# A change to a kernel

A Trainium2 kernel in Tile for eight cores. Each change is traced through the code before it is run; then its result is given, and at the end why.

## The inputs

From the reference program:

~~~python
kernel_name = 'mk_adaln_d1_jaxref_r8_b4ba29'
~~~

The reference program's inputs, by name, type and shape, before any split over the cores:

~~~text
L0_attn_u: bfloat16 [1, 2048, 128]
L0_attn_log_A: bfloat16 [128]
L0_attn_W_B: bfloat16 [128, 128]
L0_attn_b_B: bfloat16 [128]
L0_attn_W_C: bfloat16 [128, 128]
L0_attn_b_C: bfloat16 [128]
L0_attn_W_D: bfloat16 [128, 128]
L0_attn_b_D: bfloat16 [128]
L0_attn_log_dt: bfloat16 [1]
L0_ffn_router_w: bfloat16 [160, 128]
L0_ffn_expert_bias: bfloat16 [160]
L0_ffn_w_gate: bfloat16 [160, 64, 128]
L0_ffn_w_down: bfloat16 [160, 128, 64]
L0_ffn_w_gate_shared: bfloat16 [64, 128]
L0_ffn_w_down_shared: bfloat16 [128, 64]
L0_c: bfloat16 [1, 128]
L0_wmod: bfloat16 [128, 768]
~~~

## The kernel

This version passes the check below.

~~~python
import numpy as np
import concourse.bass as bass
from concourse import mybir
BF = mybir.dt.bfloat16
F32 = mybir.dt.float32
AF = mybir.ActivationFunctionType
ALU = mybir.AluOpType
RG = [list(range(8))]
EPS = 1e-5
SHARD = ("core_a", "core_b", "hbm")
def input_shard_spec():
    return {"L0_attn_u": (None, SHARD, None), "L0_ffn_w_gate": (None, SHARD, None)}
def bc(ap, n):
    return ap.unsqueeze(1).broadcast_to([ap.shape[0], n, ap.shape[1]])
def carry_table():
    t = np.zeros((8, 16), np.float32)
    for c in range(8):
        for j in range(8):
            t[c, j] = 256 * max(c - 1 - j, 0)
            t[c, 8 + j] = 1.0 if j < c else 0.0
    return np.ascontiguousarray(np.broadcast_to(t[:, None, :], (8, 128, 16))).reshape(8 * 128, 16)
def kernel(tc, ins, outs):
    nc = tc.nc
    table = nc.inline_tensor(carry_table(), name="carry_table")
    with (
        tc.sbuf_pool(name="w", bufs=1) as w,
        tc.sbuf_pool(name="hp", bufs=7) as hp,
        tc.psum_pool(name="ap", bufs=1) as accp,
        tc.manual_schedule(),
    ):
        body(tc, nc, ins, outs[0], table, w, hp, accp)
def body(tc, nc, ins, out, table, w, hp, accp):
    V, S, T, G, D = nc.vector, nc.scalar, nc.tensor, nc.gpsimd, nc.sync
    WG, WD = ins["L0_ffn_w_gate"], ins["L0_ffn_w_down"]
    al = w.tile([128, 8, 1], F32, name="al")
    wgT = [w.tile([128, 8, 2, 128], BF, name="wgT%d" % k) for k in range(4)]
    rem = w.tile([128, 8, 4, 128], BF, name="rem")
    S.preload_act_table_set("natural_log_exp_and_others")
    pid = S.partition_id()
    x = w.tile([128, 2, 128], BF, name="x")
    D.dma_start(out=x[:], in_=ins["L0_attn_u"][0].rearrange("(p j) d -> p j d", j=2))
    cols = w.tile([128, 5], BF, name="cols")
    D.dma_start(out=cols[:, 0:1], in_=ins["L0_c"][0:1, :].rearrange("a d -> d a"))
    wmod = w.tile([128, 768], BF, name="wmod")
    D.dma_start(out=wmod[:], in_=ins["L0_wmod"][:, :])
    wB = w.tile([128, 128], BF, name="wB")
    D.dma_start(out=wB[:], in_=ins["L0_attn_W_B"][:, :])
    wC = w.tile([128, 128], BF, name="wC")
    D.dma_start(out=wC[:], in_=ins["L0_attn_W_C"][:, :])
    wD = w.tile([128, 128], BF, name="wD")
    D.dma_start(out=wD[:], in_=ins["L0_attn_W_D"][:, :])
    wgl = w.tile([128, 10, 128], BF, name="wgl")
    D.dma_start(out=wgl[:, 0:8, :], in_=WG[0:128])
    wd = w.tile([128, 128, 64], BF, name="wd")
    cuts = [5 * q for q in range(8)] + [40 + 8 * q for q in range(12)]
    for a, b in zip(cuts, cuts[1:]):
        D.dma_start(out=wd[:, a:b, :], in_=WD[0:128, a:b, :])
    D.dma_start(out=wgl[:, 8:10, :], in_=WG[128:160].rearrange("e (g s) h -> (e g) s h", s=2))
    ctab = w.tile([128, 16], F32, name="ctab")
    S.dma_start(out=ctab[:], in_=table[bass.ds(pid * 128, 128), :])
    rows = w.tile([1, 320], BF, name="rows")
    identf = w.tile([128, 128], F32, name="identf")
    G.memset(identf[:], 0.0)
    G.affine_select(out=identf[:], in_=identf[:], compare_op=ALU.not_equal, fill=1.0, base=0,
                    pattern=[[-1, 128]], channel_multiplier=1)
    G.dma_start(out=cols[:, 2:3], in_=ins["L0_attn_log_A"][:].unsqueeze(1))
    G.dma_start(out=cols[:, 1:2], in_=ins["L0_attn_log_dt"][:].unsqueeze(0).broadcast_to([128, 1]))
    G.dma_start(out=rows[0:1, 0:128], in_=ins["L0_attn_b_B"][:].unsqueeze(0))
    G.dma_start(out=rows[0:1, 160:320], in_=ins["L0_ffn_expert_bias"][:].unsqueeze(0))
    G.dma_start(out=cols[:, 3:4], in_=ins["L0_attn_b_C"][:].unsqueeze(1))
    G.dma_start(out=cols[:, 4:5], in_=ins["L0_attn_b_D"][:].unsqueeze(1))
    iota = w.tile([128, 256], F32, name="iota")
    G.iota(iota[:], pattern=[[1, 256]], base=1, channel_multiplier=0, allow_small_or_imprecise_dtypes=True)
    rw = w.tile([80, 2, 128], BF, name="rw")
    G.dma_start(out=rw[:], in_=ins["L0_ffn_router_w"][:, :].rearrange("(p j) h -> p j h", j=2))
    wgs = w.tile([64, 128], BF, name="wgs")
    G.dma_start(out=wgs[:], in_=ins["L0_ffn_w_gate_shared"][:, :])
    wds = w.tile([128, 64], BF, name="wds")
    G.dma_start(out=wds[:], in_=ins["L0_ffn_w_down_shared"][:, :])
    onesb = w.tile([128, 256], BF, name="onesb")
    V.memset(onesb[:], 1.0)
    eps = w.tile([128, 1], F32, name="eps")
    V.memset(eps[:], EPS)
    onesf = w.tile([128, 128], F32, name="onesf")
    V.memset(onesf[:], 1.0)
    identb = w.tile([128, 128], BF, name="identb")
    V.tensor_copy(out=identb[:], in_=identf[:])
    y = [accp.tile([128, 128], F32, tag="AB"[j], name="y%d" % j) for j in range(2)]
    def stats(src, tag):
        st = w.tile([128, 2, 6], F32, name="st" + tag)
        mv = w.tile([128, 2, 2], F32, name="mv" + tag)
        for j in range(2):
            V.bn_stats(out=st[:, j, :], in_=src[j])
        for j in range(2):
            V.bn_aggr(out=mv[:, j, :], in_=st[:, j, :])
        rs = w.tile([128, 2], F32, name="rs" + tag)
        S.activation(rs[:], mv[:, :, 1], AF.Ln, bias=eps[:])
        S.activation(rs[:], rs[:], AF.Exp, scale=-0.5)
        return mv, rs
    def normalize(src, dst, mv, rs, tag):
        nm = w.tile([128, 1], F32, name="nm" + tag)
        V.scalar_tensor_tensor(out=nm[:], in0=mv[:, 1, 0:1], scalar=-1.0, in1=rs[:, 1:2], op0=ALU.mult, op1=ALU.mult)
        S.activation(dst[1][:], src[1], AF.Identity, bias=nm[:], scale=rs[:, 1:2])
        V.tensor_scalar(out=dst[0][:], in0=src[0], scalar1=mv[:, 0, 0:1], scalar2=rs[:, 0:1],
                        op0=ALU.subtract, op1=ALU.mult)
    early = tc.collective(replica_groups=RG, shared_outs=[al[:], rem[:]] + [t[:] for t in wgT], sems=6)
    cc = early.__enter__()
    with tc.psum_pool(name="pp", bufs=1) as pp:
        warm = pp.tile([128, 128], F32, tag="p5", name="warm")
        def keep_warm(n):
            for _ in range(n):
                T.matmul(warm[:], lhsT=onesb[:, 0:128], rhs=onesb[:, 0:128], start=True, stop=True)
        keep_warm(27)
        silf = w.tile([128, 1], F32, name="silf")
        S.activation(silf[:], cols[:, 0:1], AF.Exp, scale=-1.0)
        mv1, rs1 = stats([x[:, 0, :], x[:, 1, :]], "1")
        V.tensor_scalar(out=silf[:], in0=silf[:], scalar1=1.0, scalar2=None, op0=ALU.add)
        V.reciprocal(out=silf[:], in_=silf[:])
        sil = w.tile([128, 2], BF, name="sil")
        V.tensor_tensor(out=sil[:, 0:1], in0=silf[:], in1=cols[:, 0:1], op=ALU.mult)
        V.scalar_tensor_tensor(out=sil[:, 1:2], in0=silf[:], scalar=cols[:, 0:1], in1=sil[:, 0:1],
                               op0=ALU.mult, op1=ALU.subtract)
        xn = [w.tile([128, 128], F32, name="xn%d" % j) for j in range(2)]
        normalize([x[:, 0, :], x[:, 1, :]], xn, mv1, rs1, "1")
        modp = pp.tile([128, 6, 2], F32, tag="p0", name="modp")
        for k in range(6):
            T.matmul(modp[:, k, :], lhsT=wmod[:, k * 128:(k + 1) * 128], rhs=sil[:], start=True, stop=True)
        mod = w.tile([128, 6], F32, name="mod")
        V.tensor_reduce(out=mod[:], in_=modp[:], axis=mybir.AxisListType.X, op=ALU.add)
        sa, ca, ga, sb, cb, gb = (mod[:, k:k + 1] for k in range(6))
        V.tensor_scalar(out=mod[:, 1::3], in0=mod[:, 1::3], scalar1=1.0, scalar2=None, op0=ALU.add)
        wbt = pp.tile([128, 128], BF, tag="p1", name="wbt")
        T.transpose(wbt[:], wB[:], identb[:])
        wBT = w.tile([128, 128], BF, name="wBT")
        S.copy(out=wBT[:], in_=wbt[:])
        tx = []
        for j in range(2):
            tx.append(pp.tile([128, 128], F32, tag="p%d" % (2 + j), name="tx"))
            T.transpose(tx[j][:], xn[j][:], identf[:])
        dtA = w.tile([128, 2], F32, name="dtA")
        S.activation(dtA[:], cols[:, 1:3], AF.Exp)
        hT = w.tile([128, 256], BF, name="hT")
        V.tensor_scalar(out=hT[:, 0::2], in0=tx[0][:], scalar1=ca, scalar2=sa, op0=ALU.mult, op1=ALU.add)
        S.activation(hT[:, 1::2], tx[1][:], AF.Identity, bias=sa, scale=ca)
        nega = w.tile([128, 1], F32, name="nega")
        V.scalar_tensor_tensor(out=nega[:], in0=dtA[:, 0:1], scalar=-1.0, in1=dtA[:, 1:2], op0=ALU.mult, op1=ALU.mult)
        abar = w.tile([128, 1], F32, name="abar")
        S.activation(abar[:], nega[:], AF.Exp)
        keep_warm(2)
        bu = pp.tile([128, 256], F32, tag="p4", name="bu")
        T.matmul(bu[:], lhsT=rows[0:1, 0:128], rhs=onesb[0:1, :], start=True, stop=False)
        T.matmul(bu[:], lhsT=wBT[:], rhs=hT[:], start=False, stop=True)
        sg = w.tile([128, 2], F32, name="sg")
        gab = mod[:, 2::3]
        V.tensor_scalar(out=sg[:], in0=gab, scalar1=0.0, scalar2=2.0, op0=ALU.is_ge, op1=ALU.mult)
        V.scalar_tensor_tensor(out=gab, in0=gab, scalar=-1.0, in1=gab, op0=ALU.mult, op1=ALU.max)
        V.tensor_scalar(out=gab, in0=gab, scalar1=0.25, scalar2=None, op0=ALU.max)
        V.scalar_tensor_tensor(out=gab, in0=sg[:], scalar=-1.0, in1=gab, op0=ALU.add, op1=ALU.mult)
        bsum = w.tile([128, 1], F32, name="bsum")
        G.tensor_tensor(out=bsum[:], in0=cols[:, 3:4], in1=cols[:, 4:5], op=ALU.add)
        diag = w.tile([128, 128], F32, name="diag")
        G.tensor_scalar(out=diag[:], in0=identf[:], scalar1=bsum[:], scalar2=ga, op0=ALU.mult, op1=ALU.mult)
        xs = w.tile([128, 256], F32, name="xs")
        V.tensor_tensor_scan(out=xs[:], data0=abar[:].broadcast_to([128, 256]), data1=bu[:], initial=0.0,
                             op0=ALU.mult, op1=ALU.add)
        inc = cc.remote_dma_broadcast_einops(al[:], xs[:, 255:256], remote_sem=cc.sems[0], repeat="R p f -> S p R f")
        wT = w.tile([128, 8, 128], BF, name="wT")
        rT = w.tile([128, 4, 128], BF, name="rT")
        def flip(tag, k0):
            tp = pp.tile([128, 4, 128], BF, tag=tag, name="tp")
            for k in range(4):
                T.transpose(tp[:, k, :], wgl[:, k0 + k, :], identb[:])
            S.copy(out=wT[:, k0:k0 + 4, :], in_=tp[:])
        def send(k):
            return cc.remote_dma_broadcast_einops(
                wgT[k][:].rearrange("p r s e -> p r (s e)"), wT[:, 2 * k:2 * k + 2, :].rearrange("p s e -> p (s e)"),
                remote_sem=cc.sems[1 + k], repeat="R p f -> S p R f")
        wCs = w.tile([128, 128], F32, name="wCs")
        V.tensor_scalar(out=wCs[:], in0=wC[:], scalar1=ga, scalar2=dtA[:, 0:1], op0=ALU.mult, op1=ALU.mult)
        wDs = w.tile([128, 128], BF, name="wDs")
        V.tensor_scalar(out=wDs[:], in0=wD[:], scalar1=ga, scalar2=None, op0=ALU.mult)
        apow = w.tile([128, 256], F32, name="apow")
        coef = w.tile([128, 8], F32, name="coef")
        S.activation(apow[:], iota[:], AF.Exp, scale=nega[:])
        S.activation(coef[:], ctab[:, 0:8], AF.Exp, scale=nega[:])
        V.tensor_tensor(out=coef[:], in0=coef[:], in1=ctab[:, 8:16], op=ALU.mult)
        for j in range(2):
            T.matmul(y[j][:], lhsT=identb[:], rhs=x[:, j, :], start=True, stop=False)
        flip("p0", 0)
        flip("p4", 4)
        incs = [send(0), send(1)]
        tcf = pp.tile([128, 128], F32, tag="p2", name="tcf")
        T.transpose(tcf[:], wCs[:], identf[:])
        tdb = pp.tile([128, 128], BF, tag="p3", name="tdb")
        T.transpose(tdb[:], wDs[:], identb[:])
        wCT = w.tile([128, 128], F32, name="wCT")
        V.tensor_copy(out=wCT[:], in_=tcf[:])
        wDT = w.tile([128, 128], BF, name="wDT")
        V.tensor_copy(out=wDT[:], in_=tdb[:])
        for j in range(2):
            T.matmul(y[j][:], lhsT=onesf[:], rhs=diag[:], start=False, stop=False)
        for j in range(2):
            T.matmul(y[j][:], lhsT=xs[:, j::2], rhs=wCT[:], start=False, stop=False)
            T.matmul(y[j][:], lhsT=hT[:, j::2], rhs=wDT[:], start=False, stop=False)
        gbi = w.tile([128, 1], F32, name="gbi")
        V.reciprocal(out=gbi[:], in_=gb)
        dgs = w.tile([128, 2, 128], F32, name="dgs")
        G.tensor_scalar(out=dgs[:, 0, :], in0=identf[:], scalar1=gb, scalar2=None, op0=ALU.mult)
        G.tensor_scalar(out=dgs[:, 1, :], in0=identf[:], scalar1=gbi[:], scalar2=None, op0=ALU.mult)
        cc.wait_inc(cc.sems[0], inc, acquire=[al[:]])
        carry = w.tile([128, 1], F32, name="carry")
        cj = w.tile([128, 8], F32, name="cj")
        V.scalar_tensor_tensor(out=cj[:], in0=al[:, :, 0], scalar=1.0, in1=coef[:], op0=ALU.mult, op1=ALU.mult,
                               accum_out=carry[:])
        wcc = w.tile([128, 128], F32, name="wcc")
        V.tensor_scalar(out=wcc[:], in0=wCT[:], scalar1=carry[:], scalar2=None, op0=ALU.mult)
        for j in range(2):
            T.matmul(y[j][:], lhsT=apow[:, j::2], rhs=wcc[:], start=False, stop=True)
        ts = pp.tile([128, 512], BF, tag="p1", name="ts")
        for j in range(2):
            T.transpose(ts[:, 192 + 80 * j:272 + 80 * j], rw[:, j, :], identb[0:80, 0:80])
        T.transpose(ts[:, 0:64], wgs[:], identb[0:64, 0:64])
        T.transpose(ts[0:64, 64:192], wds[:], identb[:])
        wgsT = w.tile([128, 64], BF, name="wgsT")
        S.copy(out=wgsT[:], in_=ts[:, 0:64])
        wdsT = w.tile([64, 128], BF, name="wdsT")
        S.copy(out=wdsT[:], in_=ts[0:64, 64:192])
        mv2, rs2 = stats([y[0][:], y[1][:]], "2")
        gbp = pp.tile([128, 2, 128], F32, tag="p0", name="gbp")
        T.matmul(gbp[:].rearrange("p a b -> p (a b)"), lhsT=onesf[:], rhs=dgs[:].rearrange("p a b -> p (a b)"),
                 start=True, stop=True)
        keep_warm(8)
        rwT = w.tile([128, 160], F32, name="rwT")
        V.tensor_copy(out=rwT[:].rearrange("h (p j) -> h j p", j=2), in_=ts[:, 192:352].rearrange("h (j p) -> h j p", j=2))
        xn2 = [w.tile([128, 128], F32, name="xn2%d" % j) for j in range(2)]
        normalize([y[0][:], y[1][:]], xn2, mv2, rs2, "2")
        S.preload_act_table_set("sigmoid_and_others")
        h2f = w.tile([128, 256], F32, name="h2f")
        tx2 = []
        for j in range(2):
            tx2.append(pp.tile([128, 128], F32, tag="p%d" % (2 + j), name="tx2"))
            T.transpose(tx2[j][:], xn2[j][:], identf[:])
        for j in range(2):
            V.tensor_scalar(out=h2f[:, j * 128:(j + 1) * 128], in0=tx2[j][:], scalar1=cb, scalar2=sb,
                            op0=ALU.mult, op1=ALU.add)
        h2 = w.tile([128, 256], BF, name="h2")
        V.tensor_copy(out=h2[:], in_=h2f[:])
        lg = pp.tile([128, 2, 160], F32, tag="p5", name="lg")
        T.matmul(lg[:], lhsT=onesb[0:1, 0:128], rhs=bc(rows[0:1, 160:320], 2), start=True, stop=False)
        for j in range(2):
            T.matmul(lg[:, j, :], lhsT=h2f[:, j * 128:(j + 1) * 128], rhs=rwT[:], start=False, stop=(j == 1))
        pr = w.tile([128, 2, 160], F32, name="pr")
        S.activation(pr[:], lg[:], AF.Sigmoid)
        S.preload_act_table_set("silu_and_others")
        gbr = w.tile([128, 2, 128], F32, name="gbr")
        x1g = w.tile([128, 2, 128], F32, name="x1g")
        V.tensor_copy(out=gbr[:], in_=gbp[:])
        for j in range(2):
            V.tensor_tensor(out=x1g[:, j, :], in0=y[j][:], in1=gbr[:, 1, :], op=ALU.mult)
        for k in range(2):
            cc.wait_inc(cc.sems[1 + k], incs[k], acquire=[wgT[k][:]])
    with tc.psum_pool(name="zp", bufs=3, reuse_waits="tile") as zp:
        xa = w.tile([128, 8, 2, 128], BF, name="xa")
        groups = []
        for k in range(3):
            for q in range(4):
                tiles = [(wgT[k][:, r, s, :], wd[:, :, 8 * r + 2 * k + s]) for r in (2 * q, 2 * q + 1) for s in range(2)]
                groups.append((tiles, 0, 2, 0))
        for j in range(2):
            for q in range(2):
                tiles = [(wgT[3][:, r, s, :], wd[:, :, 8 * r + 6 + s]) for r in range(4 * q, 4 * q + 4) for s in range(2)]
                groups.append((tiles, j, j + 1, 0))
            for q in range(2):
                tiles = [(rem[:, r, s, :], rem[:, r, 2 + s, :]) for r in range(4 * q, 4 * q + 4) for s in range(2)]
                groups.append((tiles, j, j + 1, 1))
        n = len(groups)
        h1s, hws = {}, {}
        facc = {}
        cT = w.tile([128, 2, 256], BF, name="cT")
        def up(g):
            tiles, a, b, m = groups[g]
            z = zp.tile([128, 1024], F32, tag="z", name="z")
            wdt = 128 * (b - a)
            for k, (lhsT, _) in enumerate(tiles):
                T.matmul(z[:, k * wdt:(k + 1) * wdt], lhsT=lhsT, rhs=h2[:, a * 128:b * 128], start=True, stop=True)
            h1s[g] = hp.tile([128, 1024], BF, name="h1")
            S.activation(h1s[g][:], z[:], AF.Silu)
        def gate(g):
            tiles, a, b, m = groups[g]
            hws[g] = hp.tile([128, 1024], BF, name="hw")
            shape = "p (k t) -> p k t"
            V.tensor_tensor(out=hws[g][:].rearrange(shape, k=len(tiles)), in0=h1s[g][:].rearrange(shape, k=len(tiles)),
                            in1=bc(cT[:, m, a * 128:b * 128], len(tiles)), op=ALU.mult)
        def down(g):
            tiles, a, b, m = groups[g]
            for k, (_, rhs) in enumerate(tiles):
                for j in range(a, b):
                    c0 = (k * (b - a) + j - a) * 128
                    last = k == len(tiles) - 1 and g == (15 if j == 0 else 19)
                    T.matmul(facc[j][:], lhsT=hws[g][:, c0:c0 + 128], rhs=rhs, start=False, stop=last)
        zs = zp.tile([64, 256], F32, tag="z", name="zs")
        T.matmul(zs[:], lhsT=wgsT[:], rhs=h2[:], start=True, stop=True)
        hs = w.tile([64, 256], BF, name="hs")
        S.activation(hs[:], zs[:], AF.Silu)
        facc[0] = accp.tile([128, 128], F32, tag="A", name="facc0")
        T.matmul(facc[0][:], lhsT=identf[:], rhs=x1g[:, 0, :], start=True, stop=False)
        up(0)
        wdrl = w.tile([128, 32, 8], BF, name="wdrl")
        S.dma_start(out=wdrl[:], in_=WD[128:160, :, bass.ds(pid * 8, 8)].rearrange("e h i -> h e i"))
        up(1)
        up(2)
        T.matmul(facc[0][:], lhsT=hs[:, 0:128], rhs=wdsT[:], start=False, stop=False)
        mx = w.tile([128, 2, 8], F32, name="mx")
        zap = w.tile([128, 2, 160], F32, name="zap")
        for j in range(2):
            V.max(out=mx[:, j, :], in_=pr[:, j, :])
        for j in range(2):
            V.match_replace(out=zap[:, j, :], in_to_replace=mx[:, j, :], in_values=pr[:, j, :], imm_value=0.0)
        ssum = w.tile([128, 2], F32, name="ssum")
        V.tensor_reduce(out=ssum[:], in_=mx[:], axis=mybir.AxisListType.X, op=ALU.add)
        V.tensor_scalar(out=ssum[:], in0=ssum[:], scalar1=1e-9, scalar2=0.4, op0=ALU.add, op1=ALU.mult)
        tw = w.tile([128, 2, 160], F32, name="tw")
        V.tensor_tensor(out=tw[:, :, 0:128], in0=pr[:, :, 0:128], in1=zap[:, :, 0:128], op=ALU.subtract)
        G.tensor_tensor(out=tw[:, :, 128:160], in0=pr[:, :, 128:160], in1=zap[:, :, 128:160], op=ALU.subtract)
        V.reciprocal(out=ssum[:], in_=ssum[:])
        cx = w.tile([128, 2, 128], BF, name="cx")
        cxr = w.tile([128, 2, 32, 4], BF, name="cxr")
        ctp = accp.tile([128, 2, 128], BF, tag="B", name="ctp")
        for j in range(2):
            V.tensor_scalar(out=cx[:, j, :], in0=tw[:, j, 0:128], scalar1=ssum[:, j:j + 1], scalar2=None, op0=ALU.mult)
            T.transpose(ctp[:, j, :], cx[:, j, :], identb[:])
        V.tensor_copy(out=cT[:, 0, :], in_=ctp[:].rearrange("e j p -> e (j p)"))
        for j in range(2):
            G.tensor_scalar(out=cxr[:, j], in0=tw[:, j, 128:160].unsqueeze(2).broadcast_to([128, 32, 4]),
                            scalar1=ssum[:, j:j + 1], scalar2=None, op0=ALU.mult)
        incs += [send(2), send(3)]
        wdrp = w.tile([128, 2, 32, 4], BF, name="wdrp")
        G.tensor_copy(out=wdrp[:], in_=wdrl[:].rearrange("h e (g s) -> h s e g", s=2))
        facc[1] = accp.tile([128, 128], F32, tag="B", name="facc1")
        up(3)
        T.matmul(facc[1][:], lhsT=identf[:], rhs=x1g[:, 1, :], start=True, stop=False)
        T.matmul(facc[1][:], lhsT=hs[:, 128:256], rhs=wdsT[:], start=False, stop=False)
        ob = [w.tile([128, 128], BF, name="ob%d" % j) for j in range(2)]
        def finish(j):
            V.tensor_tensor(out=ob[j][:], in0=facc[j][:], in1=gbr[:, 0, :], op=ALU.mult)
            return cx2.remote_dma_broadcast_einops(xa[:, :, j, :], ob[j][:], remote_sem=cx2.sems[j], repeat="R p f -> S p R f")
        for g in range(n):
            if g == 4:
                tp2 = zp.tile([128, 4, 128], BF, tag="z", name="tp2")
                for k in range(2):
                    T.transpose(tp2[:, k, :], wgl[:, 8 + k, :], identb[:])
                for k in range(2):
                    T.transpose(tp2[:, 2 + k, :], wdrp[:, k, :, :].rearrange("h e g -> h (e g)"), identb[:])
                V.tensor_copy(out=rT[:], in_=tp2[:])
                incr = cc.remote_dma_broadcast_einops(
                    rem[:].rearrange("p r s e -> p r (s e)"), rT[:].rearrange("p s e -> p (s e)"), remote_sem=cc.sems[5],
                    repeat="R p f -> S p R f")
                for k in (2, 3):
                    cc.wait_inc(cc.sems[1 + k], incs[k], acquire=[wgT[k][:]])
                cc.wait_inc(cc.sems[5], incr, acquire=[rem[:]])
                early.__exit__(None, None, None)
            if g + 4 < n:
                up(g + 4)
            gate(g)
            if g == 8:
                ctr = zp.tile([128, 2, 128], BF, tag="z", name="ctr")
                for j in range(2):
                    T.transpose(ctr[:, j, :], cxr[:, j].rearrange("t e g -> t (e g)"), identb[:])
                V.tensor_copy(out=cT[:, 1, :], in_=ctr[:].rearrange("e j p -> e (j p)"))
            down(g)
            if g == 16:
                late = tc.collective(replica_groups=RG, shared_outs=[xa[:]], sems=2)
                cx2 = late.__enter__()
            if g == 17:
                inc2 = [finish(0)]
        inc2.append(finish(1))
        for j in range(2):
            cx2.wait_inc(cx2.sems[j], inc2[j], acquire=[xa[:, :, j, :]])
        late.__exit__(None, None, None)
        D.dma_start(out=out[0].rearrange("(r p j) d -> p r (j d)", r=8, p=128), in_=xa[:].rearrange("p r j d -> p r (j d)"))
~~~

## The check

Each version is built for the chip and then run in the instruction-level simulator with its race detector on. The run must end, and the outputs must be finite and agree with the reference within bounds. A version can fail by a data race, a semaphore race, a deadlock, NaN or inf, wrong values, a read of memory that it has not written, or a refusal by the build. The simulator fills memory that was never written with NaN and refuses most reads of bytes that still belong to an earlier tile. Tile gives a tile its slot at its first write; tiles of one tag take their slots in the order in which the code first writes them, while other ready work may be reordered; a deadlock over slots is found when the kernel is built.

## Change 1, to the kernel above

~~~diff
--- before.py
+++ after.py
@@ -24,7 +24,7 @@
     table = nc.inline_tensor(carry_table(), name="carry_table")
     with (
         tc.sbuf_pool(name="w", bufs=1) as w,
-        tc.sbuf_pool(name="hp", bufs=7) as hp,
+        tc.sbuf_pool(name="hp", bufs=8) as hp,
         tc.psum_pool(name="ap", bufs=1) as accp,
         tc.manual_schedule(),
     ):
@@ -94,8 +94,11 @@
         for j in range(2):
             V.bn_aggr(out=mv[:, j, :], in_=st[:, j, :])
         rs = w.tile([128, 2], F32, name="rs" + tag)
-        S.activation(rs[:], mv[:, :, 1], AF.Ln, bias=eps[:])
-        S.activation(rs[:], rs[:], AF.Exp, scale=-0.5)
+        if tag == "1":
+            S.activation(rs[:], mv[:, :, 1], AF.Ln, bias=eps[:])
+            S.activation(rs[:], rs[:], AF.Exp, scale=-0.5)
+        else:
+            G.tensor_scalar(out=rs[:], in0=mv[:, :, 1], scalar1=EPS, scalar2=-0.5, op0=ALU.add, op1=ALU.pow)
         return mv, rs
     def normalize(src, dst, mv, rs, tag):
         nm = w.tile([128, 1], F32, name="nm" + tag)
@@ -188,6 +191,7 @@
             T.matmul(y[j][:], lhsT=identb[:], rhs=x[:, j, :], start=True, stop=False)
         flip("p0", 0)
         flip("p4", 4)
+        S.preload_act_table_set("silu_and_others")
         incs = [send(0), send(1)]
         tcf = pp.tile([128, 128], F32, tag="p2", name="tcf")
         T.transpose(tcf[:], wCs[:], identf[:])
@@ -202,11 +206,8 @@
         for j in range(2):
             T.matmul(y[j][:], lhsT=xs[:, j::2], rhs=wCT[:], start=False, stop=False)
             T.matmul(y[j][:], lhsT=hT[:, j::2], rhs=wDT[:], start=False, stop=False)
-        gbi = w.tile([128, 1], F32, name="gbi")
-        V.reciprocal(out=gbi[:], in_=gb)
-        dgs = w.tile([128, 2, 128], F32, name="dgs")
-        G.tensor_scalar(out=dgs[:, 0, :], in0=identf[:], scalar1=gb, scalar2=None, op0=ALU.mult)
-        G.tensor_scalar(out=dgs[:, 1, :], in0=identf[:], scalar1=gbi[:], scalar2=None, op0=ALU.mult)
+        dgs = w.tile([128, 128], F32, name="dgs")
+        G.tensor_scalar(out=dgs[:], in0=identf[:], scalar1=gb, scalar2=None, op0=ALU.mult)
         cc.wait_inc(cc.sems[0], inc, acquire=[al[:]])
         carry = w.tile([128, 1], F32, name="carry")
         cj = w.tile([128, 8], F32, name="cj")
@@ -221,42 +222,41 @@
             T.transpose(ts[:, 192 + 80 * j:272 + 80 * j], rw[:, j, :], identb[0:80, 0:80])
         T.transpose(ts[:, 0:64], wgs[:], identb[0:64, 0:64])
         T.transpose(ts[0:64, 64:192], wds[:], identb[:])
+        gbp = pp.tile([128, 128], F32, tag="p3", name="gbp")
+        T.matmul(gbp[:], lhsT=onesf[:], rhs=dgs[:], start=True, stop=True)
+        lg = pp.tile([128, 2, 160], F32, tag="p4", name="lg")
+        T.matmul(lg[:], lhsT=onesb[0:1, 0:128], rhs=bc(rows[0:1, 160:320], 2), start=True, stop=False)
+        keep_warm(8)
+        rwT = w.tile([128, 160], F32, name="rwT")
+        S.copy(out=rwT[:].rearrange("h (p j) -> h j p", j=2), in_=ts[:, 192:352].rearrange("h (j p) -> h j p", j=2))
         wgsT = w.tile([128, 64], BF, name="wgsT")
         S.copy(out=wgsT[:], in_=ts[:, 0:64])
+        mv2, rs2 = stats([y[0][:], y[1][:]], "2")
+        xn2 = [w.tile([128, 128], F32, name="xn2%d" % j) for j in range(2)]
+        normalize([y[0][:], y[1][:]], xn2, mv2, rs2, "2")
+        h2f = w.tile([128, 256], F32, name="h2f")
+        tx2 = []
+        for j in range(2):
+            tx2.append(pp.tile([128, 128], F32, tag="p%d" % (2 * j), name="tx2"))
+            T.transpose(tx2[j][:], xn2[j][:], identf[:])
+        V.tensor_scalar(out=h2f[:, 0:128], in0=tx2[0][:], scalar1=cb, scalar2=sb, op0=ALU.mult, op1=ALU.add)
+        S.activation(h2f[:, 128:256], tx2[1][:], AF.Identity, bias=sb, scale=cb)
+        h2 = w.tile([128, 256], BF, name="h2")
+        for j in range(2):
+            T.matmul(lg[:, j, :], lhsT=h2f[:, j * 128:(j + 1) * 128], rhs=rwT[:], start=False, stop=(j == 1))
+        for j in range(2):
+            V.tensor_copy(out=h2[:, j * 128:(j + 1) * 128], in_=h2f[:, j * 128:(j + 1) * 128])
         wdsT = w.tile([64, 128], BF, name="wdsT")
         S.copy(out=wdsT[:], in_=ts[0:64, 64:192])
-        mv2, rs2 = stats([y[0][:], y[1][:]], "2")
-        gbp = pp.tile([128, 2, 128], F32, tag="p0", name="gbp")
-        T.matmul(gbp[:].rearrange("p a b -> p (a b)"), lhsT=onesf[:], rhs=dgs[:].rearrange("p a b -> p (a b)"),
-                 start=True, stop=True)
-        keep_warm(8)
-        rwT = w.tile([128, 160], F32, name="rwT")
-        V.tensor_copy(out=rwT[:].rearrange("h (p j) -> h j p", j=2), in_=ts[:, 192:352].rearrange("h (j p) -> h j p", j=2))
-        xn2 = [w.tile([128, 128], F32, name="xn2%d" % j) for j in range(2)]
-        normalize([y[0][:], y[1][:]], xn2, mv2, rs2, "2")
-        S.preload_act_table_set("sigmoid_and_others")
-        h2f = w.tile([128, 256], F32, name="h2f")
-        tx2 = []
-        for j in range(2):
-            tx2.append(pp.tile([128, 128], F32, tag="p%d" % (2 + j), name="tx2"))
-            T.transpose(tx2[j][:], xn2[j][:], identf[:])
-        for j in range(2):
-            V.tensor_scalar(out=h2f[:, j * 128:(j + 1) * 128], in0=tx2[j][:], scalar1=cb, scalar2=sb,
-                            op0=ALU.mult, op1=ALU.add)
-        h2 = w.tile([128, 256], BF, name="h2")
-        V.tensor_copy(out=h2[:], in_=h2f[:])
-        lg = pp.tile([128, 2, 160], F32, tag="p5", name="lg")
-        T.matmul(lg[:], lhsT=onesb[0:1, 0:128], rhs=bc(rows[0:1, 160:320], 2), start=True, stop=False)
-        for j in range(2):
-            T.matmul(lg[:, j, :], lhsT=h2f[:, j * 128:(j + 1) * 128], rhs=rwT[:], start=False, stop=(j == 1))
         pr = w.tile([128, 2, 160], F32, name="pr")
-        S.activation(pr[:], lg[:], AF.Sigmoid)
-        S.preload_act_table_set("silu_and_others")
-        gbr = w.tile([128, 2, 128], F32, name="gbr")
-        x1g = w.tile([128, 2, 128], F32, name="x1g")
+        S.activation(pr[:], lg[:], AF.Tanh, scale=0.5)
+        gbr = w.tile([128, 128], F32, name="gbr")
         V.tensor_copy(out=gbr[:], in_=gbp[:])
-        for j in range(2):
-            V.tensor_tensor(out=x1g[:, j, :], in0=y[j][:], in1=gbr[:, 1, :], op=ALU.mult)
+        x1 = w.tile([128, 2, 128], F32, name="x1")
+        for j in range(2):
+            V.tensor_copy(out=x1[:, j, :], in_=y[j][:])
+        wdrl = w.tile([128, 32, 8], BF, name="wdrl")
+        S.dma_start(out=wdrl[:], in_=WD[128:160, :, bass.ds(pid * 8, 8)].rearrange("e h i -> h e i"))
         for k in range(2):
             cc.wait_inc(cc.sems[1 + k], incs[k], acquire=[wgT[k][:]])
     with tc.psum_pool(name="zp", bufs=3, reuse_waits="tile") as zp:
@@ -297,55 +297,69 @@
                 for j in range(a, b):
                     c0 = (k * (b - a) + j - a) * 128
                     last = k == len(tiles) - 1 and g == (15 if j == 0 else 19)
-                    T.matmul(facc[j][:], lhsT=hws[g][:, c0:c0 + 128], rhs=rhs, start=False, stop=last)
+                    T.matmul(facc[j][:], lhsT=hws[g][:, c0:c0 + 128], rhs=rhs, start=g == 0 and k == 0, stop=last)
+        for g in range(4):
+            up(g)
+        mx = w.tile([128, 2, 8], F32, name="mx")
+        zap = w.tile([128, 2, 160], F32, name="zap")
+        for j in range(2):
+            V.max(out=mx[:, j, :], in_=pr[:, j, :])
+        for j in range(2):
+            V.match_replace(out=zap[:, j, :], in_to_replace=mx[:, j, :], in_values=pr[:, j, :], imm_value=-1.0)
+        tw = w.tile([128, 2, 160], F32, name="tw")
+        ssum = w.tile([128, 2], F32, name="ssum")
+        V.tensor_reduce(out=ssum[:], in_=mx[:], axis=mybir.AxisListType.X, op=ALU.add)
+        V.tensor_scalar(out=ssum[:], in0=ssum[:], scalar1=8.0, scalar2=0.4, op0=ALU.add, op1=ALU.mult)
+        V.tensor_tensor(out=tw[:, :, 0:128], in0=pr[:, :, 0:128], in1=zap[:, :, 0:128], op=ALU.subtract)
+        V.tensor_scalar(out=ssum[:], in0=ssum[:], scalar1=0.8e-9, scalar2=None, op0=ALU.add)
+        V.reciprocal(out=ssum[:], in_=ssum[:])
+        cx = w.tile([128, 2, 128], BF, name="cx")
+        cxr = w.tile([128, 2, 32, 4], BF, name="cxr")
+        ctp = accp.tile([128, 2, 128], BF, tag="B", name="ctp")
+        for j in range(2):
+            V.tensor_scalar(out=cx[:, j, :], in0=tw[:, j, 0:128], scalar1=ssum[:, j:j + 1], scalar2=None, op0=ALU.mult)
+            T.transpose(ctp[:, j, :], cx[:, j, :], identb[:])
+        V.tensor_copy(out=cT[:, 0, :], in_=ctp[:].rearrange("e j p -> e (j p)"))
+        G.tensor_tensor(out=tw[:, :, 128:160], in0=pr[:, :, 128:160], in1=zap[:, :, 128:160], op=ALU.subtract)
+        incs += [send(2), send(3)]
+        for j in range(2):
+            G.tensor_scalar(out=cxr[:, j], in0=tw[:, j, 128:160].unsqueeze(2).broadcast_to([128, 32, 4]),
+                            scalar1=ssum[:, j:j + 1], scalar2=None, op0=ALU.mult)
+        wdrp = w.tile([128, 2, 32, 4], BF, name="wdrp")
+        G.tensor_copy(out=wdrp[:], in_=wdrl[:].rearrange("h e (g s) -> h s e g", s=2))
+        up(4)
         zs = zp.tile([64, 256], F32, tag="z", name="zs")
         T.matmul(zs[:], lhsT=wgsT[:], rhs=h2[:], start=True, stop=True)
         hs = w.tile([64, 256], BF, name="hs")
         S.activation(hs[:], zs[:], AF.Silu)
-        facc[0] = accp.tile([128, 128], F32, tag="A", name="facc0")
-        T.matmul(facc[0][:], lhsT=identf[:], rhs=x1g[:, 0, :], start=True, stop=False)
-        up(0)
-        wdrl = w.tile([128, 32, 8], BF, name="wdrl")
-        S.dma_start(out=wdrl[:], in_=WD[128:160, :, bass.ds(pid * 8, 8)].rearrange("e h i -> h e i"))
-        up(1)
-        up(2)
-        T.matmul(facc[0][:], lhsT=hs[:, 0:128], rhs=wdsT[:], start=False, stop=False)
-        mx = w.tile([128, 2, 8], F32, name="mx")
-        zap = w.tile([128, 2, 160], F32, name="zap")
-        for j in range(2):
-            V.max(out=mx[:, j, :], in_=pr[:, j, :])
-        for j in range(2):
-            V.match_replace(out=zap[:, j, :], in_to_replace=mx[:, j, :], in_values=pr[:, j, :], imm_value=0.0)
-        ssum = w.tile([128, 2], F32, name="ssum")
-        V.tensor_reduce(out=ssum[:], in_=mx[:], axis=mybir.AxisListType.X, op=ALU.add)
-        V.tensor_scalar(out=ssum[:], in0=ssum[:], scalar1=1e-9, scalar2=0.4, op0=ALU.add, op1=ALU.mult)
-        tw = w.tile([128, 2, 160], F32, name="tw")
-        V.tensor_tensor(out=tw[:, :, 0:128], in0=pr[:, :, 0:128], in1=zap[:, :, 0:128], op=ALU.subtract)
-        G.tensor_tensor(out=tw[:, :, 128:160], in0=pr[:, :, 128:160], in1=zap[:, :, 128:160], op=ALU.subtract)
-        V.reciprocal(out=ssum[:], in_=ssum[:])
-        cx = w.tile([128, 2, 128], BF, name="cx")
-        cxr = w.tile([128, 2, 32, 4], BF, name="cxr")
-        ctp = accp.tile([128, 2, 128], BF, tag="B", name="ctp")
-        for j in range(2):
-            V.tensor_scalar(out=cx[:, j, :], in0=tw[:, j, 0:128], scalar1=ssum[:, j:j + 1], scalar2=None, op0=ALU.mult)
-            T.transpose(ctp[:, j, :], cx[:, j, :], identb[:])
-        V.tensor_copy(out=cT[:, 0, :], in_=ctp[:].rearrange("e j p -> e (j p)"))
-        for j in range(2):
-            G.tensor_scalar(out=cxr[:, j], in0=tw[:, j, 128:160].unsqueeze(2).broadcast_to([128, 32, 4]),
-                            scalar1=ssum[:, j:j + 1], scalar2=None, op0=ALU.mult)
-        incs += [send(2), send(3)]
-        wdrp = w.tile([128, 2, 32, 4], BF, name="wdrp")
-        G.tensor_copy(out=wdrp[:], in_=wdrl[:].rearrange("h e (g s) -> h s e g", s=2))
-        facc[1] = accp.tile([128, 128], F32, tag="B", name="facc1")
-        up(3)
-        T.matmul(facc[1][:], lhsT=identf[:], rhs=x1g[:, 1, :], start=True, stop=False)
-        T.matmul(facc[1][:], lhsT=hs[:, 128:256], rhs=wdsT[:], start=False, stop=False)
+        for j in range(2):
+            facc[j] = accp.tile([128, 128], F32, tag="AB"[j], name="facc%d" % j)
+        ot = w.tile([128, 2, 128], F32, name="ot")
         ob = [w.tile([128, 128], BF, name="ob%d" % j) for j in range(2)]
         def finish(j):
-            V.tensor_tensor(out=ob[j][:], in0=facc[j][:], in1=gbr[:, 0, :], op=ALU.mult)
+            V.tensor_tensor(out=ot[:, j, :], in0=facc[j][:], in1=gbr[:], op=ALU.mult)
+            V.tensor_tensor(out=ob[j][:], in0=ot[:, j, :], in1=x1[:, j, :], op=ALU.add)
             return cx2.remote_dma_broadcast_einops(xa[:, :, j, :], ob[j][:], remote_sem=cx2.sems[j], repeat="R p f -> S p R f")
         for g in range(n):
-            if g == 4:
+            gate(g)
+            if g == 8:
+                ctr = zp.tile([128, 2, 128], BF, tag="z", name="ctr")
+                for j in range(2):
+                    T.transpose(ctr[:, j, :], cxr[:, j].rearrange("t e g -> t (e g)"), identb[:])
+                V.tensor_copy(out=cT[:, 1, :], in_=ctr[:].rearrange("e j p -> e (j p)"))
+            down(g)
+            if g == 0:
+                for j in range(2):
+                    T.matmul(facc[j][:], lhsT=hs[:, j * 128:(j + 1) * 128], rhs=wdsT[:], start=False, stop=False)
+            if g == 2:
+                for k in (2, 3):
+                    cc.wait_inc(cc.sems[1 + k], incs[k], acquire=[wgT[k][:]])
+            if g == 8:
+                cc.wait_inc(cc.sems[5], incr, acquire=[rem[:]])
+                early.__exit__(None, None, None)
+            if g + 5 < n:
+                up(g + 5)
+            if g == 5:
                 tp2 = zp.tile([128, 4, 128], BF, tag="z", name="tp2")
                 for k in range(2):
                     T.transpose(tp2[:, k, :], wgl[:, 8 + k, :], identb[:])
@@ -355,19 +369,6 @@
                 incr = cc.remote_dma_broadcast_einops(
                     rem[:].rearrange("p r s e -> p r (s e)"), rT[:].rearrange("p s e -> p (s e)"), remote_sem=cc.sems[5],
                     repeat="R p f -> S p R f")
-                for k in (2, 3):
-                    cc.wait_inc(cc.sems[1 + k], incs[k], acquire=[wgT[k][:]])
-                cc.wait_inc(cc.sems[5], incr, acquire=[rem[:]])
-                early.__exit__(None, None, None)
-            if g + 4 < n:
-                up(g + 4)
-            gate(g)
-            if g == 8:
-                ctr = zp.tile([128, 2, 128], BF, tag="z", name="ctr")
-                for j in range(2):
-                    T.transpose(ctr[:, j, :], cxr[:, j].rearrange("t e g -> t (e g)"), identb[:])
-                V.tensor_copy(out=cT[:, 1, :], in_=ctr[:].rearrange("e j p -> e (j p)"))
-            down(g)
             if g == 16:
                 late = tc.collective(replica_groups=RG, shared_outs=[xa[:]], sems=2)
                 cx2 = late.__enter__()
~~~

### Trace

**Step 1. Inventory, in diff order.**
- `hp` bufs 7 to 8: one more `h1` and one more `hw` slot.
- `stats`: tag "2" uses `G.tensor_scalar` add/pow in place of Ln/Exp.
- `S.preload_act_table_set("silu_and_others")` moves up behind the flips.
- `gbi` goes; `dgs` shrinks to [128,128].
- Second layer norm: `gbp` p0 to p3, `lg` p5 to p4, `tx2` p2/p3 to p0/p2. `rwT` is copied by S, and half of `h2f` by S.
- Router: Sigmoid becomes `Tanh, scale=0.5`; the replacement is -1.0, with 8.0 and 0.8e-9 added.
- `x1g` becomes `x1`; the residual is added in `finish` through `ot`.
- `facc` opens with `start=g == 0 and k == 0`; the `hs` matmuls follow `down(0)`.
- Loop: lookahead 5; waits at g==2 and g==8; `tp2`/`incr` at g==5.

**Step 2. SBUF and `hp`.** A slot is 1024 × 2 = 2048 B, so the two names grow by 4096 B. The largest tiles are `wgT` 4 × 4096 = 16384, `rem` 8192, `wd` 16384, `hp` 32768 and `xa` 4096, with the rest mostly about 1 KiB or less. That is far under about 208 KiB. `up(g+5)` writes the `h1` slot of g-3, whose reader `gate(g-3)` is already issued. At g=14 `up(19)` takes the slot of h1[11], and `gate(11)` precedes it.

**Step 3. Is the pow legal, and are its inputs ready?** `mv[:, :, 1]` is [128,2] fp32 in SBUF, written by V's `bn_aggr`; `rs` is in SBUF. G touches no PSUM here. Both scalars are immediates. The value is (var+1e-5)^-0.5, the same as exp(-0.5 ln(var+eps)). Nothing here supplies a negative base. The Trainium skill does not list which ALU ops GpSimd has, so pow there stays a small build risk.

**Step 4. Activation tables.** After the early preload, S runs Identity, copies, Tanh and Silu. The Exp calls for `apow` and `coef` come earlier, and tag "2" no longer needs Ln or Exp. Is Tanh in the Silu set? The Trainium skill's ScalarE page does not give that set's list; it says a back-end pass puts a load before any activation that needs one. A missing member would then cost a table load.

**Step 5. PSUM tags in `pp`, in first-write order.**
- p0: `modp`, flip, `tx2[0]`. The flip is read by `S.copy` into `wT`.
- p1: `wbt`, `ts`.
- p2: `tx[0]`, `tcf`, `tx2[1]`; `tcf` is read by `wCT`.
- p3: `tx[1]`, `tdb`, `gbp`; `tdb` is read by `wDT`.
- p4: `bu`, flip, `lg`; the scan reads `bu`, S reads the flip.
- p5: `warm` only.

Each earlier reader is issued before the next writer, so no slot waits on a later instruction. The six tags and A, B fill eight banks.

Can another group clear `lg`'s bits? `lg` is 320 fp32 = 1280 B in its own bank. The bias matmul has `start=True` and covers both halves; then `keep_warm` writes p5 and the transposes write p0 and p2. The two accumulating matmuls therefore add onto set bits.

**Step 6. The moved copies.** `rwT` is read by the `lg` matmuls and S writes it before them in code. Its ranges `ts[:, 192:352]` are covered by transposes 192–271 and 272–351. `wgsT` and `wdsT` are written before `zs` and the `hs` matmuls. `h2f[:, 0:128]` comes from V on p0 and `h2f[:, 128:256]` from S on p2; the S form scale=`cb`, bias=`sb` equals V's mult/add. Both halves of `h2` are copied before `up(0)`.

**Step 7. Router algebra.** sigmoid(x) = (1+tanh(x/2))/2 is monotone, so the top eight agree. At those places `zap` = -1, so `tw` = tanh+1 = 2σ; elsewhere it is 0. `ssum` = (Σtanh+8)·0.4 + 0.8e-9 = 0.8(Σσ+1e-9), and 2σ over that equals σ/(0.4(Σσ+1e-9)), the old weight. The reciprocal follows the second add, and both `cx` and `cxr` follow the reciprocal. Does G's `tw[:, :, 128:160]` precede its use? It precedes both `cxr` instructions on G, with Tile supplying the dependency.

**Step 8. Residual.** Before: (x1/gb + acc)·gb. Now: acc·gb + x1. `gbr` is [128,128], matching `gbr[:]` in `finish`. `gbp` = ones.T @ diag(gb) puts gb[d] in column d of every row. No printed use of `gbi`, `x1g` or `gbr[:, 0, :]` remains. Both planes of `ot` are written before being read.

**Step 9. Banks A and B.** A: `y0`, read by stats, normalize and `x1`, then `facc0`. B: `y1`, `ctp`, `facc1`. `ctp` is read by V's copy into `cT`, and `gate(0)` needs `cT` before `down(0)` writes `facc1`. Group 0 has a=0, b=2, so at k=0 both j get `start=True`, each in its own bank. Its k=1..3, then the `hs` matmuls, then g=1.. accumulate. For g=12..15 only j=0; for 16..19 only j=1. `stop` falls at g=15 and g=19, and both finishes come later. No `start=True` recurs in those banks.

**Step 10. The `z` slots.** Three slots of 4 KiB take six banks. Order: up0–up4, `zs`, up5, up6, and so on. `up(3)` waits for Silu 0, and `zs` (sixth) waits for Silu 2. Silu needs only the matmuls and an `h1` slot. Can Silu stall on `h1`? Silu 8 reuses slot 0, and `gate(0)` precedes `up(8)` (g=3). `tp2` follows `up(10)` and is read by V's `rT` copy; `ctr` follows `up(12)` and is read before `down(8)`. Every freeing reader comes earlier in code, so no cycle appears.

**Step 11. Remote data.** Groups 8–11 read `wgT[2]`; `up(8)` comes at g=3, after the g==2 wait for both k=2 and 3. `wgT[3]` first appears in `up(12)` at g=7. `rem` first appears in `up(14)` at g=9; its wait is at g==8 and `incr` was assigned at g==5. Each send precedes its wait on every core, and sems 0–5 each serve one send. `rT` needs `wdrp`, written by G before the loop from `wdrl`, whose load moved earlier. `early` exits at g==8; `late` enters at g==16.

`cT[:, 1]` is written at g==8 and first read in `gate(14)`.

**Step 12. Weighing.** No fault is established. The riskiest new access is `up(14)` reading `rem`, closed by `cc.wait_inc(cc.sems[5], incr, acquire=[rem[:]])` at g==8, one trip before. What remains open is pow on GpSimd and membership of Tanh in the set. The forecast is that the version should pass.

Verdict before the run: it passes the check (chance of passing: 83 in 100).

### Result

The version was refused by the build.

~~~text
AssertionError: tensor_scalar on nc.gpsimd: op0=add and op1=pow must each be one of bypass, add, subtract, mult, max, min, is_equal, is_gt, is_ge, is_le, is_lt, the Pool engine's TENSOR_SCALAR op set (neuron-cc: NCC_IXCG966 "Instruction engine check failed (Pool)"; a bit-vector op pair is a Vector-engine-only form there, NCC_IBIR766). not_equal and the bit-vector ops run on nc.vector.tensor_scalar; divide, pow, mod and abs_max on neither engine's tensor_scalar
~~~

## Trying a fix

The message refuses `tensor_scalar on nc.gpsimd` with op0=add and op1=pow. That is the line change 1 put into `stats` for tag "2": `scalar1=EPS, scalar2=-0.5, op0=ALU.add, op1=ALU.pow`. `add` is in the listed Pool set; `pow` is not, a risk step 3 left open. The message excludes pow from the Vector engine's `tensor_scalar` too, so changing G to V cures nothing. A repair must supply (var+1e-5)^-0.5 from other operations. The Ln/Exp pair kept for tag "1" does so, with `eps` as bias and scale -0.5. It uses the set `natural_log_exp_and_others`, so the early Silu preload has to move behind the second `stats` call, or Ln and Exp would follow a switch away from their set. No other printed line uses pow.

~~~diff
--- before.py
+++ after.py
@@ -95,9 +95,6 @@
             V.bn_aggr(out=mv[:, j, :], in_=st[:, j, :])
         rs = w.tile([128, 2], F32, name="rs" + tag)
-        if tag == "1":
-            S.activation(rs[:], mv[:, :, 1], AF.Ln, bias=eps[:])
-            S.activation(rs[:], rs[:], AF.Exp, scale=-0.5)
-        else:
-            G.tensor_scalar(out=rs[:], in0=mv[:, :, 1], scalar1=EPS, scalar2=-0.5, op0=ALU.add, op1=ALU.pow)
+        S.activation(rs[:], mv[:, :, 1], AF.Ln, bias=eps[:])
+        S.activation(rs[:], rs[:], AF.Exp, scale=-0.5)
         return mv, rs
     def normalize(src, dst, mv, rs, tag):
@@ -192,5 +189,4 @@
         flip("p0", 0)
         flip("p4", 4)
-        S.preload_act_table_set("silu_and_others")
         incs = [send(0), send(1)]
         tcf = pp.tile([128, 128], F32, tag="p2", name="tcf")
@@ -233,4 +229,5 @@
         S.copy(out=wgsT[:], in_=ts[:, 0:64])
         mv2, rs2 = stats([y[0][:], y[1][:]], "2")
+        S.preload_act_table_set("silu_and_others")
         xn2 = [w.tile([128, 128], F32, name="xn2%d" % j) for j in range(2)]
         normalize([y[0][:], y[1][:]], xn2, mv2, rs2, "2")
~~~

The refused instruction is gone, and both layer norms use the Ln/Exp form of the passing kernel, with the Silu preload after the last Exp. No tile, slot or semaphore is added, so steps 5, 9, 10 and 11 still hold. The build stopped before the run, so a second fault may be hidden: Tanh's place in the Silu set, the router's rounding, or the order of the later waits. The traced order favours a pass. Chance of passing: 85 in 100.

The patched version passed the check.

The run confirms that the patched version builds and passes; it was not run on a chip. The patch cures the fault for the check: the refused operation is gone and (var+1e-5)^-0.5 comes from Ln and Exp again. It gives up two parts of the change: the second norm's `rs` off the Scalar engine, and the early Silu preload. The preload's move was not tested alone, so the run does not prove it necessary.

## Why change 1 failed

The rule is the build's, printed in its message: each op of a `tensor_scalar` on `nc.gpsimd` is tested against the Pool engine's op set, when the instruction is made, so operands, shapes and values play no part. Before the change `stats` took the power on the Scalar engine through Ln and Exp, and the Pool `tensor_scalar` calls used `mult` alone, so nothing met the limit.

On a chip. The build refuses this version, so no program exists and nothing reaches a chip.

The trace in hindsight. Step 3 went wrong. It met the exact line, checked memory, immediates and algebra, then wrote that pow on GpSimd "stays a small build risk"; step 12 repeated it as open and still forecast a pass. The printed lines show that this is the only `ALU.pow` in the version; the other G `tensor_scalar` calls use mult alone. That marks an unproven pair of op and engine; knowing the Pool op set settles it.

Step 2 holds: besides the tiles it names, only `wgl` at 2560 B, `wT` at 2048 B, `wmod` at 1536 B and `pr`, `zap` and `tw` at 1280 B each exceed 1 KiB, so its "mostly about 1 KiB or less" and its conclusion about space are right.

Step 10's "`up(8)` (g=3)" is right for lookahead 5. The trace named no second fault, and the patched version showed none. It kept Tanh behind the Silu preload, so the item that step 12 left open beside pow did not fail the check.

To carry over. When a change moves arithmetic to another engine, check each ALU op against that engine's op set for that instruction form: pow, like divide, mod and abs_max, is refused in `tensor_scalar` on `nc.gpsimd`, and on `nc.vector` too. An op that no passing line uses on that engine is an open question, not a small risk.
